# # Last image's tail: all box sums finished before the p7 product, ScalarE tail order rearranged, longer matmul warm-up

A Trainium2 kernel in raw Bass, reviewed for correctness before it was run.

## The reference

~~~python
import numpy as np
import jax
import jax.numpy as jnp
def _softmax(x, axis=-1):
    return jax.nn.softmax(x, axis=axis)
def _gelu(x):
    return jax.nn.gelu(x, approximate=True)
def _silu(x):
    return jax.nn.silu(x)
def _sigmoid(x):
    return jax.nn.sigmoid(x)
def _layernorm(x, axis=-1, eps=1e-5):
    m = jnp.mean(x, axis=axis, keepdims=True)
    v = jnp.var(x, axis=axis, keepdims=True)
    return (x - m) / jnp.sqrt(v + eps)
def _scatter_add(tgt, idx, src, axis=0):
    return tgt.at[idx].add(src)
def _segment_sum(src, seg, n):
    return jax.ops.segment_sum(src, seg, n)
kernel_name = 'mk_conv_seq_d1_conv_nchw128_aab832'
def setup_inputs(seed: int = 0):
    np.random.seed(seed)
    _w = jnp.asarray
    def _rec_inputs():
        import jax
        import jax.numpy as jnp
        _gk = jax.random.key(seed)
        x = -0.0002928 + 1 * jax.random.normal(jax.random.fold_in(_gk, 1), (8, 128, 64, 64), jnp.float32)
        return x
    x = _rec_inputs()
    def _L0_conv_setup():
        import math
        import jax, jax.numpy as jnp
        import numpy as np
        def _unfold(x, kh, kw, dh, dw, ph, pw):
            n, c, h, w = x.shape
            xp = jnp.pad(x, ((0, 0), (0, 0), (ph, ph), (pw, pw)))
            patches = jnp.stack([xp[:, :, i * dh:i * dh + h, j * dw:j * dw + w] for i in range(kh) for j in range(kw)], axis=2)
            return patches
        key = jax.random.key(seed)
        k1, k2, k3, k4 = jax.random.split(key, 4)
        n, c, h, w = (8, 128, 64, 64)
        x = jax.random.normal(k1, (n, c, h, w), dtype=jnp.float32)
        p1_w = 0.1 * jax.random.normal(k2, (1, c, h, 1), dtype=jnp.float32)
        p7_w = jax.random.normal(k3, (c, c), dtype=jnp.float32) / np.sqrt(c)
        p10_w = jax.random.normal(k4, (c * 21, c // 4), dtype=jnp.float32) / np.sqrt(c // 4)
        return {'x': x, 'p1_w': p1_w, 'p7_w': p7_w, 'p10_w': p10_w}
    _L0_conv_all = _L0_conv_setup()
    _L0_conv_in = {k: v for k, v in _L0_conv_all.items() if k in ('p1_w', 'p7_w', 'p10_w', )}
    del _L0_conv_all
    return {
        "x": x,
        "L0_conv_p1_w": _L0_conv_in["p1_w"],
        "L0_conv_p7_w": _L0_conv_in["p7_w"],
        "L0_conv_p10_w": _L0_conv_in["p10_w"],
    }
def reference(x, L0_conv_p1_w, L0_conv_p7_w, L0_conv_p10_w):
    import jax
    import jax.numpy as jnp
    def _L0_conv_ref(x, p1_w, p7_w, p10_w):
        import math
        import jax, jax.numpy as jnp
        import numpy as np
        def _unfold(x, kh, kw, dh, dw, ph, pw):
            n, c, h, w = x.shape
            xp = jnp.pad(x, ((0, 0), (0, 0), (ph, ph), (pw, pw)))
            patches = jnp.stack([xp[:, :, i * dh:i * dh + h, j * dw:j * dw + w] for i in range(kh) for j in range(kw)], axis=2)
            return patches
        n, c, h, w = x.shape
        g = 4
        t1 = p1_w * x
        t2 = x + t1
        t4 = jax.nn.relu(x)
        t5 = _unfold(x, 3, 7, 1, 1, 1, 3)
        t7 = jnp.einsum('oc,nchw->nohw', p7_w, t4)
        t8 = _unfold(t7, 1, 5, 1, 3, 0, 6)
        t9 = x[:, :, None] - t8
        xg = t2.reshape(n, g, c // g, h, w)
        wg = p10_w.reshape(g, c * 21 // g, c // g)
        t10 = jnp.einsum('ngihw,goi->ngohw', xg, wg).reshape(n, c * 21, h, w)
        t1f = t1.reshape(n, c, h * w)
        t5f = t5.reshape(n, c * 21, h * w)
        t11 = jnp.einsum('nck,nmk->ncm', t1f, t5f) / math.sqrt(h * w)
        t12 = t9.mean(2)
        t13 = jnp.einsum('ncm,nmk->nck', t11, t10.reshape(n, c * 21, h * w))
        t13 = t13.reshape(n, c, h, w) / math.sqrt(c * 21)
        return jnp.maximum(t13, t12)
    def _gn(v, G=32, eps=1e-5):
        B_, C_, H_, W_ = v.shape
        g = v.reshape(B_, G, C_ // G, H_, W_)
        m = jnp.mean(g, axis=(2, 3, 4), keepdims=True)
        s = jnp.var(g, axis=(2, 3, 4), keepdims=True)
        return ((g - m) / jnp.sqrt(s + eps)).reshape(v.shape)
    def _ln_c(v, eps=1e-6):
        m = jnp.mean(v, axis=1, keepdims=True)
        s = jnp.var(v, axis=1, keepdims=True)
        return (v - m) / jnp.sqrt(s + eps)
    def _ln_t(v, eps=1e-5):
        m = jnp.mean(v, axis=-1, keepdims=True)
        s = jnp.var(v, axis=-1, keepdims=True)
        return (v - m) / jnp.sqrt(s + eps)
    def _to_tokens(v):
        B_, C_, H_, W_ = v.shape
        return v.reshape(B_, C_, H_ * W_).transpose(0, 2, 1)
    def _from_tokens(t, like):
        B_, C_, H_, W_ = like.shape
        return t.transpose(0, 2, 1).reshape(B_, C_, H_, W_)
    x = _L0_conv_ref(x, L0_conv_p1_w, L0_conv_p7_w, L0_conv_p10_w)
    return x
_drawn_inputs = setup_inputs
def setup_inputs(seed=0):
    import zlib
    import numpy as np
    out = dict(_drawn_inputs(seed))
    spreads = {}
    factors = {}
    for name, (base, spread) in spreads.items():
        noise = np.random.default_rng([zlib.crc32(name.encode()), seed]).standard_normal(out[name].shape)
        drawn = base * np.exp(spread * noise) if base else spread * noise
        out[name] = jnp.asarray(drawn.astype(out[name].dtype))
    for name, factor in factors.items():
        out[name] = (out[name] * factor).astype(out[name].dtype)
    return out
~~~

## The kernel before

This version passed the check below.

~~~python
from contextlib import ExitStack
import concourse.bass as bass
from concourse import mybir
P = 128
N_IMG, C, H, W = 8, 128, 64, 64
GROUPS = 4
CG = C // GROUPS
KH, KW = 3, 7
TAPS = KH * KW
TILES = 32
PIX = H * W
HALF = 512
ROWS, COLS = 16, 32
UNITS = 8
FS = 4
BH, BW = 33, 35
XG = BH * BW
JH, JW = 2, 4
LO, RB_W = 3, 38
PS_W = 35
SCALE = 1.0 / ((H * W) ** 0.5 * (C * TAPS) ** 0.5)
FIFTH = -1.0 / 5.0
F32 = mybir.dt.float32
F32R = mybir.dt.float32r
ALU = mybir.AluOpType
ACT = mybir.ActivationFunctionType
EXTRAS = {
    0: [],
    1: [("T", 0)],
    2: [("T", 1), ("F", 0)],
    3: [("T", 2), ("F", 1)],
    4: [("T", 3), ("F", 2)],
    5: [("T", 4), ("F", 3)],
    6: [("F", 4), ("T", 5), ("F", 5)],
    7: [("T", 6), ("F", 6), ("T", 7), ("F", 7)],
}
FIRST_F = {u: next((h for kind, h in extras if kind == "F"), 0) for u, extras in EXTRAS.items()}
def conv_seq_kernel(nc, x_nat, x_pix, x_conv, p1, p1T, p7T, p10, out):
    with ExitStack() as ctx:
        def sb(name, shape, dt=F32):
            return ctx.enter_context(nc.sbuf_tensor(name, shape, dt))
        def psum(name, shape):
            return ctx.enter_context(nc.psum_tensor(name, shape, F32))
        def sem(name):
            return ctx.enter_context(nc.semaphore(name))
        conv_w_hi = sb("conv_w_hi", [P, GROUPS, JH, JW, P], F32R)
        conv_w_lo = sb("conv_w_lo", [P, GROUPS, JH, JW, P], F32R)
        p7_raw = sb("p7_raw", [P, P])
        p7_hi = sb("p7_hi", [P, P], F32R)
        p7_lo = sb("p7_lo", [P, P], F32R)
        p1_sb = sb("p1_sb", [P, H])
        p1_plus = sb("p1_plus", [P, H])
        xg_raw = sb("xg_raw", [P, XG])
        xg_hi = sb("xg_hi", [P, 2, XG], F32R)
        xg_lo = sb("xg_lo", [P, 2, XG], F32R)
        xn = sb("xn", [P, FS, 2 * HALF])
        xT = sb("xT", [P, 2, 2 * HALF])
        p1T_sb = sb("p1T_sb", [P, TILES, C])
        t1f = sb("t1f", [P, 2, HALF])
        t1T = sb("t1T", [P, TILES, 2, C], F32R)
        yT_hi = sb("yT_hi", [P, TILES, GROUPS * CG], F32R)
        yT_lo = sb("yT_lo", [P, TILES, GROUPS * CG], F32R)
        a_cross = sb("a_cross", [P, P])
        aT = sb("aT", [P, P])
        aT_hi = sb("aT_hi", [P, P], F32R)
        aT_lo = sb("aT_lo", [P, P], F32R)
        relu_pad = sb("relu_pad", [P, 2, ROWS, RB_W])
        pair_sum = sb("pair_sum", [P, 2, ROWS, PS_W])
        box = sb("box", [P, 2, ROWS, COLS])
        box_hi = sb("box_hi", [P, 2, HALF], F32R)
        box_lo = sb("box_lo", [P, 2, HALF], F32R)
        t2 = sb("t2", [P, 2, HALF])
        t2_hi = sb("t2_hi", [P, 2, HALF], F32R)
        t2_lo = sb("t2_lo", [P, 2, HALF], F32R)
        out_sb = sb("out_sb", [P, 2, HALF])
        w_raw = xn[:].rearrange("p f k -> p (f k)")[:, 0:GROUPS * TAPS * CG]
        w_hi = yT_hi[:].rearrange("p t m -> p (t m)")[:, 0:GROUPS * TAPS * CG]
        w_lo = yT_lo[:].rearrange("p t m -> p (t m)")[:, 0:GROUPS * TAPS * CG]
        last_box = [p1T_sb[:, 8 * f:8 * f + 8, :].rearrange("p t c -> p (t c)") for f in range(FS)]
        pool_relu = xT[:].rearrange("p s k -> p (s k)")[:, 0:2 * ROWS * RB_W].rearrange(
            "p (w a b) -> p w a b", w=2, a=ROWS)
        pool_pair = xg_raw[:, 0:2 * ROWS * PS_W].rearrange("p (w a b) -> p w a b", w=2, a=ROWS)
        out_slots = [out_sb[:, 0, :], out_sb[:, 1, :], t1f[:, 0, :], t1f[:, 1, :]]
        def out_slot(m, h):
            return (h + 2) % 4 if isinstance(m, int) and m == N_IMG - 1 else h % 2
        ps_conv = psum("ps_conv", [P, 2, HALF])
        ps_yT = psum("ps_yT", [P, HALF])
        ps_p7 = psum("ps_p7", [P, 2, HALF])
        ps_t13 = psum("ps_t13", [P, 2, HALF])
        ps_a = psum("ps_a", [P, 2 * P])
        last_p7_banks = [ps_conv[:, 0, :], ps_conv[:, 1, :], ps_p7[:, 0, :], ps_p7[:, 1, :]]
        w_loaded = [sem(f"w_loaded{i}") for i in range(2)]
        small_loaded = sem("small_loaded")
        xg_loaded = sem("xg_loaded")
        xn_loaded = [sem(f"xn_loaded{f}") for f in range(FS)]
        xT_loaded = [sem(f"xT_loaded{i}") for i in range(2)]
        w_zeroed = sem("w_zeroed")
        w_rest_zeroed = sem("w_rest_zeroed")
        w_rest_zeroed_dve = sem("w_rest_zeroed_dve")
        w_hi_ready = sem("w_hi_ready")
        w_lo_ready = sem("w_lo_ready")
        w_hi_placed = sem("w_hi_placed")
        w_hi_placed_pool = sem("w_hi_placed_pool")
        w_lo_placed = sem("w_lo_placed")
        p1_plus_ready = sem("p1_plus_ready")
        p7h_ready = sem("p7h_ready")
        p7l_ready = sem("p7l_ready")
        relu_zeroed = sem("relu_zeroed")
        xh_ready = sem("xh_ready")
        xl_ready = sem("xl_ready")
        conv_done = sem("conv_done")
        y_turned = sem("y_turned")
        yth_ready = sem("yth_ready")
        ytl_ready = sem("ytl_ready")
        t1_ready = sem("t1_ready")
        tth_ready = sem("tth_ready")
        ttl_ready = sem("ttl_ready")
        a_done = sem("a_done")
        a_cross_ready = sem("a_cross_ready")
        aT_steps = sem("aT_steps")
        relu_ready = sem("relu_ready")
        box_steps = sem("box_steps")
        pool_relu_zeroed = sem("pool_relu_zeroed")
        pool_relu_ready = sem("pool_relu_ready")
        pool_box_steps = sem("pool_box_steps")
        boxh_ready = sem("boxh_ready")
        boxl_ready = sem("boxl_ready")
        t2_ready = sem("t2_ready")
        t2h_ready = sem("t2h_ready")
        t2l_ready = sem("t2l_ready")
        p7_done = sem("p7_done")
        t13_done = sem("t13_done")
        base_ready = sem("base_ready")
        out_ready = sem("out_ready")
        stored = [sem(f"stored{i}") for i in range(4)]
        AT_STEPS = 3
        BOX_STEPS = 4
        def wait(eng, s, value):
            if not (isinstance(value, int) and value <= 0):
                eng.wait_ge(s, value)
        def images(eng, run):
            run(0, True, False)
            with eng.Fori(1, N_IMG - 1) as n:
                run(n, False, False)
            run(N_IMG - 1, False, True)
        LAST = N_IMG - 1
        WARM_UP = 9
        SMALL = 16 * 4
        POOL_BOX = 1
        PE_BOX = FS - 1
        DVE_BOXES = [f for f in range(FS) if f != POOL_BOX]
        BATCHES = ((0, 1), (1, GROUPS))
        def of_groups(w, batch):
            return w[:, batch[0] * TAPS * CG:batch[1] * TAPS * CG]
        block = ctx.enter_context(nc.Block())
        @block.sync
        def _(sp):
            def load_group(n, g):
                wait(sp, xh_ready, 4 * n + g)
                wait(sp, xl_ready, 4 * n + g)
                sp.dma_start(xg_raw[:], x_conv[n, g, :, :]).then_inc(xg_loaded, 16)
            def load_chunk(n, f):
                sp.dma_start(xn[:, f, :], x_nat[n, :, f, :]).then_inc(xn_loaded[f], 16)
            def load_pixels(n, f):
                wait(sp, t1_ready, 8 * n + 2 * f - 2)
                sp.dma_start(xT[:, f % 2, :], x_pix[n, f, :, :]).then_inc(xT_loaded[f % 2], 16)
            def store(n, h):
                sp.wait_ge(out_ready, 8 * n + h + 1)
                s = out_slot(n, h)
                sp.dma_start(out[n, :, h // 2, (h % 2) * HALF:(h % 2 + 1) * HALF],
                             out_slots[s]).then_inc(stored[s], 16)
            for s in stored:
                sp.sem_inc(s, 16)
            w_src = p10.rearrange("(g c t) i -> c g (t i)", g=GROUPS, t=TAPS)
            for i, (g0, g1) in enumerate(BATCHES):
                for b in range(4):
                    sp.dma_start(of_groups(w_raw[CG * b:CG * (b + 1), :], (g0, g1)).rearrange(
                        "p (g m) -> p g m", g=g1 - g0), w_src[:, g0:g1, :]).then_inc(w_loaded[i], 16)
                if i == 0:
                    load_group(0, 0)
            sp.dma_start(p1_sb[:], p1).then_inc(small_loaded, 16)
            sp.dma_start(p7_raw[:], p7T).then_inc(small_loaded, 16)
            load_pixels(0, 0)
            load_group(0, 1)
            for rh in range(2):
                sp.dma_start(p1T_sb[P // 2 * rh:P // 2 * (rh + 1), :, :],
                             p1T[rh, :, :].unsqueeze(0).broadcast_to([P // 2, TILES, C])).then_inc(small_loaded, 16)
            load_pixels(0, 1)
            def image(n, first, last):
                load_group(n, 2)
                if first:
                    sp.wait_ge(w_hi_ready, 2)
                    sp.wait_ge(w_lo_ready, 2)
                load_pixels(n, 2)
                load_group(n, 3)
                if not first:
                    store(n - 1, 0)
                load_pixels(n, 3)
                for f in range(FS):
                    if not first:
                        store(n - 1, 2 * f + 1)
                    load_chunk(n, f)
                    if not last and f in (0, 2):
                        load_group(n + 1, f // 2)
                    if not first and f < FS - 1:
                        store(n - 1, 2 * f + 2)
                    if not last and f in (1, 2):
                        load_pixels(n + 1, f - 1)
            images(sp, image)
            for h in range(8):
                store(LAST, h)
            for i, s in enumerate(stored):
                sp.wait_ge(s, 16 * ((4 * LAST if i < 2 else 0) + 2) + 16)
        @block.gpsimd
        def _(pool):
            for blocks in (conv_w_hi, conv_w_lo):
                nc.gpsimd.memset(blocks[:, 0:1].bitcast(F32), 0.0).then_inc(w_zeroed, 1)
            nc.gpsimd.memset(conv_w_lo[:, 1:].bitcast(F32), 0.0).then_inc(w_rest_zeroed, 1)
            pool.wait_ge(w_zeroed, 2)
            pool.wait_ge(w_rest_zeroed, 1)
            for i, batch in enumerate(BATCHES):
                pool.wait_ge(w_hi_ready, i + 1)
                if i:
                    pool.wait_ge(w_rest_zeroed_dve, 1)
                place_blocks(nc.gpsimd.tensor_copy, conv_w_hi, w_hi, (3,), batch, w_hi_placed_pool)
                pool.wait_ge(w_hi_placed_pool, i + 1)
            def t1_half(n, h):
                f = h // 2
                wait(pool, tth_ready, 8 * n + h - 1)
                wait(pool, ttl_ready, 8 * n + h - 1)
                pool.wait_ge(xT_loaded[f % 2], 16 * (2 * n + f // 2) + 16)
                nc.gpsimd.tensor_tensor(t1f[:, h % 2, :], xT[:, f % 2, (h % 2) * HALF:(h % 2 + 1) * HALF],
                                        p1T_sb[:, 4 * h:4 * h + 4, :].rearrange("p t c -> p (t c)"),
                                        ALU.mult).then_inc(t1_ready, 1)
            def t2_half(m, h, last=False):
                if last:
                    if h >= 2:
                        pool.wait_ge(t13_done, 8 * m + h - 1)
                elif h >= 2:
                    pool.wait_ge(t2h_ready, 8 * m + h - 1)
                    pool.wait_ge(t2l_ready, 8 * m + h - 1)
                else:
                    pool.wait_ge(conv_done, 8 * m + 9)
                pool.wait_ge(xn_loaded[h // 2], 16 * m + 16)
                factor = p1_plus[:, ROWS * (h // 2):ROWS * (h // 2 + 1)].unsqueeze(2).broadcast_to([P, ROWS, COLS])
                x_half = xn[:, h // 2, (h % 2) * HALF:(h % 2 + 1) * HALF].rearrange("p (a b) -> p a b", a=ROWS)
                nc.gpsimd.tensor_tensor(t2[:, h % 2, :].rearrange("p (a b) -> p a b", a=ROWS),
                                        x_half, factor, ALU.mult).then_inc(t2_ready, 1)
            pool.wait_ge(small_loaded, SMALL)
            pool.wait_ge(p1_plus_ready, 1)
            def image(n, first, last):
                for kind, h in (("t2", 0), ("t1", 0), ("t2", 1), ("t1", 1), ("t2", 2), ("t2", 3), ("t1", 2),
                                ("t2", 4), ("t1", 3), ("t2", 5), ("t1", 4), ("t2", 6), ("t1", 5), ("t2", 7),
                                ("t1", 6), ("t1", 7)):
                    if kind == "t1":
                        t1_half(n, h)
                    elif not first:
                        t2_half(n - 1, h)
            images(pool, image)
            pool.wait_ge(t1_ready, 8 * N_IMG)
            pool.wait_ge(xh_ready, 4 * N_IMG)
            pool.wait_ge(xl_ready, 4 * N_IMG)
            nc.gpsimd.memset(pool_relu, 0.0).then_inc(pool_relu_zeroed, 1)
            pool.wait_ge(pool_relu_ready, 1)
            add_box(nc.gpsimd, lambda k: pool.wait_ge(pool_box_steps, k), pool_box_steps, pool_relu, pool_pair,
                    last_box[POOL_BOX].rearrange("p (w a b) -> p w a b", w=2, a=ROWS))
            pool.wait_ge(t2h_ready, 8 * LAST)
            pool.wait_ge(t2l_ready, 8 * LAST)
            for h in range(8):
                t2_half(LAST, h, last=True)
        @block.scalar
        def _(act):
            def copy(dst, src):
                return nc.scalar.activation(dst, src, ACT.Copy)
            def split_group(s, loads):
                act.wait_ge(xg_loaded, 16 * loads)
                copy(xg_hi[:, s, :], xg_raw[:]).then_inc(xh_ready, 1)
            def relu(m, f, before=None):
                if f:
                    act.wait_ge(box_steps, BOX_STEPS * (4 * m + (f if before is None else before)))
                act.wait_ge(xn_loaded[f], 16 * m + 16)
                nc.scalar.activation(relu_pad[:, :, :, LO:LO + COLS],
                                     xn[:, f, :].rearrange("p (w a b) -> p w a b", w=2, a=ROWS),
                                     ACT.Relu).then_inc(relu_ready, 1)
            def prepare(m, h):
                if h >= 2:
                    act.wait_ge(t13_done, 8 * m + h - 1)
                act.wait_ge(box_steps, BOX_STEPS * (4 * m + h // 2 + 1))
                copy(box_hi[:, h % 2, :], box[:, h % 2, :, :].rearrange("p a b -> p (a b)")).then_inc(boxh_ready, 1)
                act.wait_ge(t2_ready, 8 * m + h + 1)
                copy(t2_hi[:, h % 2, :], t2[:, h % 2, :]).then_inc(t2h_ready, 1)
            def y_high(idx, u):
                wait(act, y_turned, idx + 1)
                copy(yT_hi[:, ROWS * (u % 2):ROWS * (u % 2 + 1), CG * (u // 2):CG * (u // 2 + 1)],
                     ps_yT[:].rearrange("p (t i) -> p t i", t=ROWS)).then_inc(yth_ready, 1)
            def a_cross_part(m):
                act.wait_ge(a_done, m + 1)
                nc.scalar.activation(a_cross[:], ps_a[:, P:2 * P], ACT.Copy,
                                     scale=SCALE).then_inc(a_cross_ready, 1)
            act.wait_ge(w_loaded[0], 64)
            copy(of_groups(w_hi, BATCHES[0]), of_groups(w_raw, BATCHES[0])).then_inc(w_hi_ready, 1)
            act.wait_ge(w_zeroed, 2)
            act.wait_ge(w_hi_ready, 1)
            place_blocks(copy, conv_w_hi, w_hi, (0, 1, 2), BATCHES[0], w_hi_placed)
            split_group(0, 1)
            act.wait_ge(w_loaded[1], 64)
            copy(of_groups(w_hi, BATCHES[1]), of_groups(w_raw, BATCHES[1])).then_inc(w_hi_ready, 1)
            act.wait_ge(w_rest_zeroed_dve, 1)
            act.wait_ge(w_hi_ready, 2)
            place_blocks(copy, conv_w_hi, w_hi, (0, 1), BATCHES[1], w_hi_placed)
            split_group(1, 2)
            place_blocks(copy, conv_w_hi, w_hi, (2,), BATCHES[1], w_hi_placed)
            act.wait_ge(small_loaded, SMALL)
            copy(p7_hi[:], p7_raw[:]).then_inc(p7h_ready, 1)
            act.wait_ge(relu_zeroed, 1)
            def next_group(n, u):
                g = u // 2 + 2
                act.wait_ge(conv_done, 8 * n + u + 1)
                split_group(g % 2, 4 * n + g + 1)
            def image(n, first, last):
                m = n - 1
                for u in range(UNITS):
                    if u == 0 and not first:
                        act.wait_ge(conv_done, 8 * n + 1)
                        relu(m, 0)
                        prepare(m, 0)
                        prepare(m, 1)
                        relu(m, 1)
                    if u == 1:
                        next_group(n, u)
                        if not first:
                            a_cross_part(m)
                        else:
                            act.wait_ge(w_hi_placed_pool, 2)
                        y_high(8 * n, 0)
                    for i, (kind, h) in enumerate(EXTRAS[u]):
                        if kind == "T":
                            act.wait_ge(t1_ready, 8 * n + h + 1)
                            copy(t1T[:, 4 * h:4 * h + 4, 0, :],
                                 t1f[:, h % 2, :].rearrange("p (t c) -> p t c", t=4)).then_inc(tth_ready, 1)
                        if i == 0:
                            y_high(8 * n + u, u)
                        if kind == "F" and not first and h + 2 < 8:
                            prepare(m, h + 2)
                    if u in (2, 4) and not first:
                        relu(m, u // 2 + 1)
                    if u == 3 or (u in (5, 7) and not last):
                        next_group(n, u)
            images(act, image)
            act.wait_ge(box_steps, BOX_STEPS * 4 * LAST)
            relu(LAST, 0)
            act.wait_ge(xn_loaded[POOL_BOX], 16 * N_IMG)
            act.wait_ge(pool_relu_zeroed, 1)
            nc.scalar.activation(pool_relu[:, :, :, LO:LO + COLS],
                                 xn[:, POOL_BOX, :].rearrange("p (w a b) -> p w a b", w=2, a=ROWS),
                                 ACT.Relu).then_inc(pool_relu_ready, 1)
            relu(LAST, DVE_BOXES[1], 1)
            a_cross_part(LAST)
            relu(LAST, DVE_BOXES[2], 2)
        @block.vector
        def _(dve):
            def low(dst, exact, high):
                return nc.vector.tensor_tensor(dst, exact, high.bitcast(F32), ALU.subtract)
            def split_group(idx, s):
                dve.wait_ge(xh_ready, idx + 1)
                low(xg_lo[:, s, :], xg_raw[:], xg_hi[:, s, :]).then_inc(xl_ready, 1)
            def box_sums(m, f, last=False):
                base = BOX_STEPS * (4 * m + (DVE_BOXES.index(f) if last else f))
                dve.wait_ge(relu_ready, base // BOX_STEPS + 1 if last else 4 * m + f + 1)
                dst = box[:]
                if last:
                    dst = last_box[f].rearrange("p (w a b) -> p w a b", w=2, a=ROWS)
                    dve.wait_ge(t1_ready, 8 * N_IMG)
                elif f:
                    dve.wait_ge(boxh_ready, 8 * m + 2 * f)
                    dve.wait_ge(boxl_ready, 8 * m + 2 * f)
                add_box(nc.vector, lambda k: dve.wait_ge(box_steps, base + k), box_steps, relu_pad, pair_sum, dst,
                        all_terms=not (last and f == PE_BOX))
            def prepare(m, h):
                dve.wait_ge(boxh_ready, 8 * m + h + 1)
                low(box_lo[:, h % 2, :], box[:, h % 2, :, :].rearrange("p a b -> p (a b)"),
                    box_hi[:, h % 2, :]).then_inc(boxl_ready, 1)
                dve.wait_ge(t2h_ready, 8 * m + h + 1)
                low(t2_lo[:, h % 2, :], t2[:, h % 2, :], t2_hi[:, h % 2, :]).then_inc(t2l_ready, 1)
            def y_low(idx, u):
                dve.wait_ge(yth_ready, idx + 1)
                at = (slice(None), slice(ROWS * (u % 2), ROWS * (u % 2 + 1)), slice(CG * (u // 2), CG * (u // 2 + 1)))
                low(yT_lo[at], ps_yT[:].rearrange("p (t i) -> p t i", t=ROWS), yT_hi[at]).then_inc(ytl_ready, 1)
            def t1_low(n, h):
                dve.wait_ge(tth_ready, 8 * n + h + 1)
                low(t1T[:, 4 * h:4 * h + 4, 1, :], t1f[:, h % 2, :].rearrange("p (t c) -> p t c", t=4),
                    t1T[:, 4 * h:4 * h + 4, 0, :]).then_inc(ttl_ready, 1)
            def turn_y(n, u):
                dve.wait_ge(conv_done, 8 * n + u + 1)
                wait(dve, yth_ready, 8 * n + u)
                wait(dve, ytl_ready, 8 * n + u)
                nc.vector.transpose(ps_yT[:], ps_conv[:, u % 2, :]).then_inc(y_turned, 1)
            def p7_bank(m, h):
                return last_p7_banks[h % 4] if isinstance(m, int) and m == LAST else ps_p7[:, h % 2, :]
            def base_half(m, h):
                dve.wait_ge(p7_done, 8 * m + h + 1)
                s = out_slot(m, h)
                stores = 4 * m + h // 2
                if isinstance(m, int) and m == LAST:
                    stores = h // 4 + (4 * LAST if s < 2 else 0)
                dve.wait_ge(stored[s], 16 * stores + 16)
                nc.vector.scalar_tensor_tensor(
                    out=out_slots[s], in0=p7_bank(m, h), scalar=FIFTH,
                    in1=xn[:, h // 2, (h % 2) * HALF:(h % 2 + 1) * HALF],
                    op0=ALU.mult, op1=ALU.add).then_inc(base_ready, 1)
            def max_half(m, h):
                s = out_slot(m, h)
                dve.wait_ge(t13_done, 8 * m + h + 1)
                dve.wait_ge(base_ready, 8 * m + h + 1)
                nc.vector.tensor_tensor(out_slots[s], ps_t13[:, h % 2, :], out_slots[s],
                                        ALU.max).then_inc(out_ready, 1)
            def join_aT(m):
                dve.wait_ge(a_cross_ready, m + 1)
                nc.vector.scalar_tensor_tensor(
                    out=aT[:], in0=ps_a[:, 0:P], scalar=SCALE, in1=a_cross[:],
                    op0=ALU.mult, op1=ALU.add).then_inc(aT_steps, 1)
            nc.vector.memset(relu_pad[:], 0.0).then_inc(relu_zeroed, 1)
            nc.vector.memset(conv_w_hi[:, 1:].bitcast(F32), 0.0).then_inc(w_rest_zeroed_dve, 1)
            for i, batch in enumerate(BATCHES):
                dve.wait_ge(w_hi_ready, i + 1)
                low(of_groups(w_lo, batch), of_groups(w_raw, batch), of_groups(w_hi, batch)).then_inc(w_lo_ready, 1)
                dve.wait_ge(w_rest_zeroed if i else w_zeroed, 2 - i)
                dve.wait_ge(w_lo_ready, i + 1)
                place_blocks(nc.vector.tensor_copy, conv_w_lo, w_lo, (0, 1, 2), batch, w_lo_placed)
                if i:
                    split_group(1, 1)
                place_blocks(nc.vector.tensor_copy, conv_w_lo, w_lo, (3,), batch, w_lo_placed)
                if i == 0:
                    split_group(0, 0)
            dve.wait_ge(small_loaded, SMALL)
            nc.vector.tensor_scalar_add(p1_plus[:], p1_sb[:], 1.0).then_inc(p1_plus_ready, 1)
            dve.wait_ge(p7h_ready, 1)
            low(p7_lo[:], p7_raw[:], p7_hi[:]).then_inc(p7l_ready, 1)
            def next_group(n, u):
                g = u // 2 + 2
                dve.wait_ge(conv_done, 8 * n + u + 1)
                split_group(4 * n + g, g % 2)
            def image(n, first, last):
                m = n - 1
                for u in range(UNITS):
                    if u != 1:
                        turn_y(n, u)
                    if u == 0 and not first:
                        box_sums(m, 0)
                        prepare(m, 0)
                        prepare(m, 1)
                    if u == 1:
                        next_group(n, u)
                    if u == 1 and not first:
                        box_sums(m, 1)
                        join_aT(m)
                        dve.wait_ge(aT_steps, AT_STEPS * m + 1)
                        nc.vector.tensor_copy(aT_hi[:], aT[:]).then_inc(aT_steps, 1)
                        dve.wait_ge(aT_steps, AT_STEPS * m + 2)
                        low(aT_lo[:], aT[:], aT_hi[:]).then_inc(aT_steps, 1)
                    if u == 1:
                        y_low(8 * n, 0)
                        turn_y(n, 1)
                    if last and u == UNITS - 1:
                        t1_low(n, 6)
                        t1_low(n, 7)
                        y_low(8 * n + u, u)
                        base_half(m, 5)
                        max_half(m, 5)
                        prepare(m, 7)
                        base_half(m, 6)
                        max_half(m, 6)
                        continue
                    if last and u == UNITS - 2:
                        base_half(m, 4)
                        max_half(m, 4)
                        y_low(8 * n + u, u)
                        prepare(m, 6)
                        t1_low(n, 5)
                        continue
                    for kind, h in EXTRAS[u]:
                        if kind == "T" and u != 6:
                            t1_low(n, h)
                        elif kind == "F" and not first:
                            base_half(m, h)
                            max_half(m, h)
                        if kind == "F" or u == 1:
                            if h == FIRST_F[u] and u != 6:
                                y_low(8 * n + u, u)
                            if not first and h + 2 < 8 and kind == "F":
                                prepare(m, h + 2)
                    if u == 6:
                        next_group(n, 5)
                        y_low(8 * n + u, u)
                        t1_low(n, 5)
                    if u in (3, 5) and not first:
                        box_sums(m, (u + 1) // 2)
                    if u == 3 or (u == 7 and not last):
                        next_group(n, u)
            images(dve, image)
            box_sums(LAST, 0, last=True)
            join_aT(LAST)
            base_half(LAST - 1, 7)
            max_half(LAST - 1, 7)
            base_half(LAST, 0)
            base_half(LAST, 1)
            box_sums(LAST, 2, last=True)
            for h in (0, 1):
                base_half(LAST, h + 2)
                max_half(LAST, h)
            box_sums(LAST, 3, last=True)
            max_half(LAST, 2)
            max_half(LAST, 3)
            for h in range(4, 8):
                base_half(LAST, h)
                max_half(LAST, h)
        @block.tensor
        def _(pe):
            def products(dst, w_parts, x_parts, start, stop):
                (wh, wl), (xh, xl) = w_parts, x_parts
                nc.tensor.matmul(dst, wh, xh, start=start, stop=False)
                nc.tensor.matmul(dst, wh, xl, start=False, stop=False)
                return nc.tensor.matmul(dst, wl, xh, start=False, stop=stop)
            def conv_unit(n, u):
                g, q = u // 2, u % 2
                pe.wait_ge(xh_ready, 4 * n + g + 1)
                pe.wait_ge(xl_ready, 4 * n + g + 1)
                wait(pe, y_turned, 8 * n + u - 1)
                xs = [part[:, g % 2, :].rearrange("p (a b) -> p a b", a=BH) for part in (xg_hi, xg_lo)]
                for jh in range(JH):
                    for jw in range(JW):
                        view = [x[:, q * ROWS + jh:q * ROWS + jh + ROWS, jw:jw + COLS] for x in xs]
                        last = products(ps_conv[:, q, :].rearrange("p (a b) -> p a b", a=ROWS),
                                        (conv_w_hi[:, g, jh, jw, :], conv_w_lo[:, g, jh, jw, :]), view,
                                        start=(jh == 0 and jw == 0), stop=(jh == JH - 1 and jw == JW - 1))
                last.then_inc(conv_done, 1)
            def y_times_t1(m):
                pe.wait_ge(yth_ready, 8 * m + 8)
                pe.wait_ge(ytl_ready, 8 * m + 8)
                pe.wait_ge(tth_ready, 8 * m + 8)
                pe.wait_ge(ttl_ready, 8 * m + 8)
                for t in range(TILES):
                    nc.tensor.matmul(ps_a[:, :], yT_hi[:, t, :], t1T[:, t, :, :].rearrange("p s c -> p (s c)"),
                                     start=(t == 0), stop=False)
                    last = nc.tensor.matmul(ps_a[:, P:2 * P], yT_lo[:, t, :], t1T[:, t, 0, :],
                                            start=False, stop=(t == TILES - 1))
                last.then_inc(a_done, 1)
            def output_half(m, h):
                s = h % 2
                pe.wait_ge(boxh_ready, 8 * m + h + 1)
                pe.wait_ge(boxl_ready, 8 * m + h + 1)
                if h >= 2:
                    pe.wait_ge(out_ready, 8 * m + h - 1)
                pe.wait_ge(aT_steps, AT_STEPS * m + AT_STEPS)
                products(ps_p7[:, s, :], (p7_hi[:], p7_lo[:]), (box_hi[:, s, :], box_lo[:, s, :]),
                         True, True).then_inc(p7_done, 1)
                pe.wait_ge(t2h_ready, 8 * m + h + 1)
                pe.wait_ge(t2l_ready, 8 * m + h + 1)
                products(ps_t13[:, s, :], (aT_hi[:], aT_lo[:]), (t2_hi[:, s, :], t2_lo[:, s, :]),
                         True, True).then_inc(t13_done, 1)
            def last_p7(h):
                f, rw = h // 2, h % 2
                if f == POOL_BOX:
                    pe.wait_ge(pool_box_steps, BOX_STEPS)
                elif f == PE_BOX:
                    pe.wait_ge(box_steps, BOX_STEPS * (4 * LAST + DVE_BOXES.index(f)) + 3)
                else:
                    pe.wait_ge(box_steps, BOX_STEPS * (4 * LAST + DVE_BOXES.index(f) + 1))
                pe.wait_ge(base_ready, 8 * LAST + h - 3)
                terms = [last_box[f][:, rw * HALF:(rw + 1) * HALF].rearrange("p (a b) -> p a b", a=ROWS)]
                if f == PE_BOX:
                    terms += [relu_pad[:, rw, :, 2 * LO:2 * LO + COLS]]
                dst = last_p7_banks[h % 4].rearrange("p (a b) -> p a b", a=ROWS)
                for i, term in enumerate(terms):
                    product = nc.tensor.matmul(dst, p7_raw[:], term, start=(i == 0), stop=(i == len(terms) - 1))
                product.then_inc(p7_done, 1)
            def last_t13(h):
                pe.wait_ge(aT_steps, AT_STEPS * LAST + 1)
                pe.wait_ge(t2_ready, 8 * LAST + h + 1)
                pe.wait_ge(out_ready, 8 * LAST + h - 1)
                nc.tensor.matmul(ps_t13[:, h % 2, :], aT[:], t2[:, h % 2, :],
                                 start=True, stop=True).then_inc(t13_done, 1)
            def image(n, first, last):
                for u in range(UNITS):
                    if first and u in (0, 2):
                        pe.wait_ge(w_hi_placed, u + 1)
                        pe.wait_ge(w_hi_placed_pool, u // 2 + 1)
                        pe.wait_ge(w_lo_placed, u + 2)
                    conv_unit(n, u)
                    if first and u == 1:
                        pe.wait_ge(p7h_ready, 1)
                        pe.wait_ge(p7l_ready, 1)
                    if u == 1 and not first:
                        y_times_t1(n - 1)
                    for kind, h in EXTRAS[u]:
                        if kind == "F" and not first and not (last and h == 7):
                            output_half(n - 1, h)
            pe.wait_ge(relu_zeroed, 1)
            zeros = relu_pad[:].rearrange("p w a b -> p (w a b)")
            for _ in range(WARM_UP):
                nc.tensor.matmul(ps_a[:, :], zeros[:, 0:P], zeros[:, 0:2 * P], start=True, stop=True)
            images(pe, image)
            y_times_t1(LAST)
            output_half(LAST - 1, 7)
            for h in range(4):
                last_p7(h)
            last_t13(0)
            last_t13(1)
            for h in range(2, 8):
                if h + 2 < 8:
                    last_p7(h + 2)
                last_t13(h)
def add_box(engine, wait_step, steps, relu, pair, dst, all_terms=True):
    engine.tensor_tensor(pair[:, 0], relu[:, 0, :, 0:PS_W], relu[:, 1, :, 1:1 + PS_W], ALU.add).then_inc(steps, 1)
    engine.tensor_tensor(pair[:, 1], relu[:, 1, :, 0:PS_W], relu[:, 0, :, 2:2 + PS_W], ALU.add).then_inc(steps, 1)
    wait_step(2)
    engine.tensor_tensor(dst, pair[:, :, :, 0:COLS], pair[:, :, :, LO:LO + COLS], ALU.add).then_inc(steps, 1)
    if all_terms:
        wait_step(3)
        engine.tensor_tensor(dst, dst, relu[:, :, :, 2 * LO:2 * LO + COLS], ALU.add).then_inc(steps, 1)
def place_blocks(copy, blocks, taps, uvs, groups, done):
    src = taps.rearrange("p (g t i) -> p g t i", g=GROUPS, t=TAPS)
    g0, g1 = groups
    last = None
    for b in uvs:
        u, v = b // 2, b % 2
        for r in range(4):
            rh, rw = r // 2, r % 2
            js = [j for j in range(JW) if 0 <= 2 * j + v - rw < KW]
            for jh in range(JH):
                dh = 2 * jh + u - rh
                if not 0 <= dh < KH:
                    continue
                lo = KW * dh + 2 * js[0] + v - rw
                last = copy(blocks[CG * b:CG * (b + 1), g0:g1, jh, js[0]:js[-1] + 1, CG * r:CG * (r + 1)],
                            src[CG * b:CG * (b + 1), g0:g1, lo:lo + 2 * len(js) - 1:2, :])
    last.then_inc(done, 1)
def kernel(**inputs):
    import numpy as np
    import concourse.bacc as bacc
    from concourse.bass_utils import run_bass_kernel_spmd
    x = np.asarray(inputs["x"])
    p1 = np.asarray(inputs["L0_conv_p1_w"])
    p7 = np.asarray(inputs["L0_conv_p7_w"])
    p10 = np.asarray(inputs["L0_conv_p10_w"])
    x_nat = np.ascontiguousarray(
        x.reshape(N_IMG, C, 2, ROWS, 2, COLS, 2).transpose(0, 1, 4, 2, 6, 3, 5)).reshape(N_IMG, C, FS, 2 * HALF)
    x_pix = np.ascontiguousarray(
        x.reshape(N_IMG, C, 4, 8, 2, COLS, 2).transpose(0, 2, 4, 6, 5, 3, 1)).reshape(N_IMG, FS, P, 2 * HALF)
    xp = np.pad(x, ((0, 0), (0, 0), (1, 1), (3, 3)))
    x_conv = np.ascontiguousarray(
        xp.reshape(N_IMG, GROUPS, CG, BH, 2, BW, 2).transpose(0, 1, 4, 6, 2, 3, 5)).reshape(N_IMG, GROUPS, P, XG)
    arrays = {
        "x_nat": x_nat,
        "x_pix": x_pix,
        "x_conv": x_conv,
        "p1": np.ascontiguousarray(p1.reshape(C, H // 2, 2).transpose(0, 2, 1)).reshape(C, H),
        "p1T": np.ascontiguousarray(p1.reshape(C, H // 2, 2).transpose(2, 1, 0)),
        "p7T": np.ascontiguousarray(p7.T),
        "p10": np.ascontiguousarray(p10),
    }
    nc = bacc.Bacc("TRN2", target_bir_lowering=False, num_devices=1)
    args = [nc.dram_tensor(name, a.shape, F32, kind="ExternalInput").ap() for name, a in arrays.items()]
    out = nc.dram_tensor("out", (N_IMG, C, FS, 2 * HALF), F32, kind="ExternalOutput").ap()
    conv_seq_kernel(nc, *args, out)
    result = run_bass_kernel_spmd(nc, [arrays], core_ids=[0]).results[0]["out"]
    return np.ascontiguousarray(
        result.reshape(N_IMG, C, 2, 2, 2, ROWS, COLS).transpose(0, 1, 3, 5, 2, 6, 4)).reshape(N_IMG, C, H, W)
~~~

## The change

The change simplifies how the final image is finished. All four box tiles are now summed completely before the p7 product. For the last tile, the fifth term is added by the vector engine instead of by a second accumulating matmul over `relu_pad`. ScalarE now scales the cross part of the attention matrix before the remaining two relus, so `join_aT(LAST)` can start sooner. The TensorE warm-up grows from 9 to 12 zero matmuls.

~~~diff
--- before.py
+++ after.py
@@ -143,12 +143,11 @@
             with eng.Fori(1, N_IMG - 1) as n:
                 run(n, False, False)
             run(N_IMG - 1, False, True)
         LAST = N_IMG - 1
-        WARM_UP = 9
+        WARM_UP = 12
         SMALL = 16 * 4
         POOL_BOX = 1
-        PE_BOX = FS - 1
         DVE_BOXES = [f for f in range(FS) if f != POOL_BOX]
         BATCHES = ((0, 1), (1, GROUPS))
         def of_groups(w, batch):
             return w[:, batch[0] * TAPS * CG:batch[1] * TAPS * CG]
@@ -353,11 +352,11 @@
             act.wait_ge(pool_relu_zeroed, 1)
             nc.scalar.activation(pool_relu[:, :, :, LO:LO + COLS],
                                  xn[:, POOL_BOX, :].rearrange("p (w a b) -> p w a b", w=2, a=ROWS),
                                  ACT.Relu).then_inc(pool_relu_ready, 1)
-            relu(LAST, DVE_BOXES[1], 1)
             a_cross_part(LAST)
-            relu(LAST, DVE_BOXES[2], 2)
+            for i, f in enumerate(DVE_BOXES[1:]):
+                relu(LAST, f, i + 1)
         @block.vector
         def _(dve):
             def low(dst, exact, high):
                 return nc.vector.tensor_tensor(dst, exact, high.bitcast(F32), ALU.subtract)
@@ -373,10 +372,9 @@
                     dve.wait_ge(t1_ready, 8 * N_IMG)
                 elif f:
                     dve.wait_ge(boxh_ready, 8 * m + 2 * f)
                     dve.wait_ge(boxl_ready, 8 * m + 2 * f)
-                add_box(nc.vector, lambda k: dve.wait_ge(box_steps, base + k), box_steps, relu_pad, pair_sum, dst,
-                        all_terms=not (last and f == PE_BOX))
+                add_box(nc.vector, lambda k: dve.wait_ge(box_steps, base + k), box_steps, relu_pad, pair_sum, dst)
             def prepare(m, h):
                 dve.wait_ge(boxh_ready, 8 * m + h + 1)
                 low(box_lo[:, h % 2, :], box[:, h % 2, :, :].rearrange("p a b -> p (a b)"),
                     box_hi[:, h % 2, :]).then_inc(boxl_ready, 1)
@@ -558,23 +556,16 @@
                 pe.wait_ge(t2l_ready, 8 * m + h + 1)
                 products(ps_t13[:, s, :], (aT_hi[:], aT_lo[:]), (t2_hi[:, s, :], t2_lo[:, s, :]),
                          True, True).then_inc(t13_done, 1)
             def last_p7(h):
-                f, rw = h // 2, h % 2
+                f = h // 2
                 if f == POOL_BOX:
                     pe.wait_ge(pool_box_steps, BOX_STEPS)
-                elif f == PE_BOX:
-                    pe.wait_ge(box_steps, BOX_STEPS * (4 * LAST + DVE_BOXES.index(f)) + 3)
                 else:
                     pe.wait_ge(box_steps, BOX_STEPS * (4 * LAST + DVE_BOXES.index(f) + 1))
                 pe.wait_ge(base_ready, 8 * LAST + h - 3)
-                terms = [last_box[f][:, rw * HALF:(rw + 1) * HALF].rearrange("p (a b) -> p a b", a=ROWS)]
-                if f == PE_BOX:
-                    terms += [relu_pad[:, rw, :, 2 * LO:2 * LO + COLS]]
-                dst = last_p7_banks[h % 4].rearrange("p (a b) -> p a b", a=ROWS)
-                for i, term in enumerate(terms):
-                    product = nc.tensor.matmul(dst, p7_raw[:], term, start=(i == 0), stop=(i == len(terms) - 1))
-                product.then_inc(p7_done, 1)
+                nc.tensor.matmul(last_p7_banks[h % 4], p7_raw[:], last_box[f][:, (h % 2) * HALF:(h % 2 + 1) * HALF],
+                                 start=True, stop=True).then_inc(p7_done, 1)
             def last_t13(h):
                 pe.wait_ge(aT_steps, AT_STEPS * LAST + 1)
                 pe.wait_ge(t2_ready, 8 * LAST + h + 1)
                 pe.wait_ge(out_ready, 8 * LAST + h - 1)
@@ -609,16 +600,15 @@
             for h in range(2, 8):
                 if h + 2 < 8:
                     last_p7(h + 2)
                 last_t13(h)
-def add_box(engine, wait_step, steps, relu, pair, dst, all_terms=True):
+def add_box(engine, wait_step, steps, relu, pair, dst):
     engine.tensor_tensor(pair[:, 0], relu[:, 0, :, 0:PS_W], relu[:, 1, :, 1:1 + PS_W], ALU.add).then_inc(steps, 1)
     engine.tensor_tensor(pair[:, 1], relu[:, 1, :, 0:PS_W], relu[:, 0, :, 2:2 + PS_W], ALU.add).then_inc(steps, 1)
     wait_step(2)
     engine.tensor_tensor(dst, pair[:, :, :, 0:COLS], pair[:, :, :, LO:LO + COLS], ALU.add).then_inc(steps, 1)
-    if all_terms:
-        wait_step(3)
-        engine.tensor_tensor(dst, dst, relu[:, :, :, 2 * LO:2 * LO + COLS], ALU.add).then_inc(steps, 1)
+    wait_step(3)
+    engine.tensor_tensor(dst, dst, relu[:, :, :, 2 * LO:2 * LO + COLS], ALU.add).then_inc(steps, 1)
 def place_blocks(copy, blocks, taps, uvs, groups, done):
     src = taps.rearrange("p (g t i) -> p g t i", g=GROUPS, t=TAPS)
     g0, g1 = groups
     last = None
~~~

## The check

The check is the build for the chip, then a run in the instruction-level simulator with its race detector on. The run must end, and the outputs must be finite and agree with the reference within bounds. The ways it can end:

A. it passes
B. a data race: two accesses to the same memory (SBUF, PSUM or DRAM) that nothing orders, a PSUM bank conflict among them
C. a semaphore race: a wait that different increments can meet, or an increment or clear that is not ordered with a wait and can change what the wait sees
D. deadlock or hang: instructions wait on each other for ever, whether the build finds the cycle, the simulator stops, or the run times out
E. NaN or inf turns up in an output or on the way
F. wrong values: finite, but they differ from the reference by more than the check allows
G. a read of memory that was never written or still holds another tile's data, or an access out of bounds
H. the build refuses the kernel: no space, an operand or instruction that the hardware rules do not allow, or a check of the builder such as low-precision accumulation
I. the chip stops the program with an error

## The review, before the run

The places that can break are the `box_steps` counts, the moved `a_cross_part(LAST)`, reuse of `relu_pad`, and the PSUM banks of `last_p7`.

**`box_steps`.** Only VectorE increments it.
- Images 0 to 6 give 7·4·4 = 112, which ScalarE awaits with `BOX_STEPS * 4 * LAST`.
- Boxes 0, 2 and 3 of the last image start at bases 112, 116 and 120. Each now adds four, so the total is 124.
- `box_sums` waits for `relu_ready` at `base // 4 + 1`: 29, 30, 31. ScalarE produces exactly these, because the pool relu uses `pool_relu_ready`.
- `last_p7` waits for 116 (f=0), 120 (f=2) and 124 (f=3). The old +3 wait is gone together with the partial sum, so no wait lies beyond the final count.
- Tile 1 still waits for `pool_box_steps` 4. The pool call never passed `all_terms`, so the new signature fits it. No use of `PE_BOX` remains.

**`relu_pad`.** The new loop calls `relu(LAST, 2, 1)` and `relu(LAST, 3, 2)`, which wait for 116 and 120. Each overwrite therefore follows the fourth add of the previous box, the last reader. TensorE no longer reads `relu_pad` in the tail. The warm-up reads it after `relu_zeroed`. Its next writer, the relu in image 1, waits for `conv_done`, which TensorE increments after the warm-up.

**Moved `a_cross_part(LAST)`.** This place deserves the least trust, because it used to sit behind the 116 wait.
- Its buffer `a_cross` was last read by `join_aT(6)`. VectorE then waits on `aT_steps` and later issues `box_sums(6, 2)` and `box_sums(6, 3)`. ScalarE's earlier wait for 112 therefore already orders that read before the write.
- Its source `ps_a` is complete at `a_done` 8. No later TensorE instruction writes that bank. VectorE reads it only after `a_cross_ready` 8, so no two engines meet in the bank.
- `aT` is overwritten at `aT_steps` 22. Its old reader, the `aT_lo` subtraction, ended at 21, which `output_half(6, 0)` awaited before TensorE could reach `a_done` 8.

**Deadlock.** `a_done` 8 comes from `y_times_t1(LAST)`, the first TensorE work after the images. It needs 64 of each of the y and t1 counters, all produced inside the image bodies. It does not need the two relus that now stand behind it.
- `last_p7(4)` needs 120 and `base_ready` 57, both earlier in VectorE order than anything that waits on it.
- `last_t13(2)` and `last_t13(3)` need `out_ready` 57 and 58, from maxima issued before `box_sums(LAST, 3)`.
- `last_p7(6)` needs 124 and 59; VectorE reaches both before it waits for `t13_done` 61.
- `last_t13(4)` then needs 59 from `max_half(LAST, 2)`, which needs `last_t13(2)`. The chain closes.

**PSUM banks.** The wait `8 * LAST + h - 3` gives 55 and 56 for h=2 and 3, after the readers `base_half(6, 6)` and `base_half(6, 7)`. It gives 57 to 60 for h=4 to 7, after the reader four halves back. The `ps_conv` banks for h=0 and 1 are free because `yth_ready` 64 follows the last transpose. Each product is now one matmul with `start=True, stop=True`. That fits the Trainium skill's PSUM page: one output of 512 fp32 fills one bank, and the first matmul overwrites.

**Shapes and values.** `last_box[f]` is 8·128 = 1024 wide. Its layout is (w, 16, 32), so the slice `(h % 2) * HALF` is row half w, as before. The fourth add reads columns 6 to 37 of the 38-wide pad. The sum has the same five terms, only rounded in a different place. `p7_raw` and the box are both plain F32.

**Same-engine hazards.** `wait_step(2)` and `wait_step(3)` cover the read-after-write that the skill's VectorE page says the pipeline drain does not. `pair_sum` reuse follows the observed third step.

**`last_box` alias.** VectorE overwrites `p1T_sb` only after `t1_ready` 64, as before.

**Warm-up.** Three more zero matmuls to `ps_a` change no counter.

Chances: A 95%, B 2%, C 0.5%, D 1%, E 0.3%, F 0.6%, G 0.2%, H 0.3%, I 0.1%.
Forecast: A.

## The result

The version passed the check.

## Which parts matter

Each of these was run through the same check:

- the change without its part at lines 613 to 620 (from `def add_box(engine, wait_step, steps, relu, pair, dst, all_terms=True)`) of the kernel before: passed the check

## Why

The run passed, which agrees with the counts and orders below; they are read from the code. No single wait was tested alone.

**The count of `box_steps`.** Only VectorE increments it.
- Seven images of four boxes with four steps give 112 before the tail.
- `box_sums(LAST, f)` takes bases 112, 116 and 120 for f = 0, 2, 3.
- The call now reads `add_box(nc.vector, lambda k: dve.wait_ge(box_steps, base + k), box_steps, relu_pad, pair_sum, dst)`, so every box adds four and the total is 124.
- For tile 3, TensorE waits for `BOX_STEPS * (4 * LAST + DVE_BOXES.index(f) + 1)`, which is 4·31 = 124.

The producer and the wait had to move together; both slips below are not run.
- If the fourth add had stayed skipped while the wait became 124, the counter would stop at 123. In TensorE's order `last_p7(6)` stands before `last_t13(4)`. VectorE finishes `box_sums(LAST, 3)` and the two maxima, then reaches `max_half(LAST, 4)`, which waits for `t13_done` 61 from `last_t13(4)`. Neither would move again.
- If the old `+ 3` wait had stayed with the full sum, TensorE could read `last_box[3]` while the fourth add was rewriting it in place. That is a data race.

**The term that changed engine.** The kernel before accumulated `relu_pad[:, rw, :, 2 * LO:2 * LO + COLS]` as a second matmul. The fourth add now reads the same columns and `last_p7` issues one matmul with `start=True, stop=True`. Keeping the second matmul as well would have counted that term twice (not run). The (w, 16, 32) layout makes `(h % 2) * HALF` the same half as the old `rw * HALF`; by the transpose that builds `x_nat`, w is the parity of the image column.

**`relu_pad` reuse.** The loop over `DVE_BOXES[1:]` gives `relu(LAST, 2, 1)` and `relu(LAST, 3, 2)`, which wait for 116 and 120 as the two written calls did. Each follows the fourth add of the box before, the last reader. Passing `i` in place of `i + 1` would wait for 112 and 116, letting ScalarE overwrite a tile still being summed (not run).

**The moved `a_cross_part(LAST)`.** It writes `a_cross`, last read by `join_aT(6)`. Two paths order that read first.
- ScalarE has already waited for `box_steps` 112. VectorE reaches that count only after waiting for `aT_steps` 19, the increment of `join_aT(6)`.
- `a_done` 8 comes from `y_times_t1(LAST)`. TensorE issues it after `output_half(6, 0)`, which waits for `aT_steps` 21.

The move adds no cycle. `a_done` 8 needs only counters filled inside the image bodies. On VectorE, `join_aT(LAST)` already stood before `box_sums(LAST, 2)`. Both ScalarE and VectorE read the bank of `ps_a`, and `dve.wait_ge(a_cross_ready, m + 1)` keeps those reads apart.

**Warm-up.** Twelve matmuls write `ps_a` and increment nothing. The later group starts with `start=(t == 0)`. ScalarE rewrites `relu_pad` in image 1 only after `conv_done` 9, which TensorE reaches after the warm-up.

**The run with a part left out.** With the old `add_box` kept, `all_terms` defaults to True and no remaining caller passes it, so the same instructions are emitted. That run passed. It agrees with the reading that the signature edit is a tidy-up and that the fourth add is switched on at the call in `box_sums`.

The evidence does not isolate the new wait, the single matmul, the ScalarE order or the warm-up. It shows no timings and no error margin.

## On a chip

The Trainium skill's TensorE page says the clock gate follows a free-running window of about 3.4 µs, so whether twelve warm-up matmuls help can only be seen on a chip. How the fp32 and F32R products round there compared with the simulator rests on nothing shown.

## The review in hindsight

The review forecast A at 95 per cent and was right. The deciding step was counting `box_steps` to 124 and matching it with the waits: "the total is 124", followed by 116, 120 and 124 for the three VectorE boxes. That closed both the hang and the early read for tile 3.

It named the moved `a_cross_part(LAST)` as the place of least trust and closed it with the 112 wait already passed on ScalarE. A second path exists through `a_done` 8 and `aT_steps` 21. The review used that path for `aT` but did not mention it for `a_cross`; the conclusion does not depend on it.

Its remark that the pool call never passed `all_terms` agrees with the run in which the old `add_box` was kept and the check still passed. No real flaw was found in the kernel. The review's "row half w" misnames the axis: by the transpose that builds `x_nat`, w is the parity of the image column. The slice it approved is the right one all the same.

## What to carry to other kernels

When a step is added to or removed from a chain that counts on a semaphore, recompute the final count and every wait on it, on all engines, with real numbers. When a term of a sum moves from one engine to another, check that it is counted once and that the consumer waits for the new last writer. When a call moves earlier in an engine's order, list the waits it used to stand behind and find what still orders each buffer it reads or writes. A default argument that no caller overrides can go without changing the instructions, if the branch its default takes is kept; the run with the old `add_box` agrees with this.
